# A change to a kernel

A Trainium2 kernel in raw Bass. Each change is traced through the code before it is run; then its result is given, and at the end why.

## The inputs

From the reference program:

~~~python
kernel_name = 'mk_recurrent_d1_jaxref_r2_c3c93b'
_drawn_inputs = setup_inputs
def setup_inputs(seed: int=0):
    np.random.seed(seed)
    _w = jnp.asarray
    def _L0_attn_setup():
        import jax, jax.numpy as jnp
        import numpy as np
        B, S, D, O = (8, 1024, 512, 512)
        key = jax.random.key(seed)
        k_in, k_a, k_bc = jax.random.split(key, 3)
        inputs = jax.random.normal(k_in, (B, S, D), dtype=jnp.float32)
        A = jax.random.uniform(k_a, (D,), minval=-0.99, maxval=0.99, dtype=jnp.float32)
        BC = jax.random.normal(k_bc, (D, O), dtype=jnp.float32) / D
        return {'inputs': inputs, 'A': A, 'BC': BC}
    _L0_attn_in = _L0_attn_setup()
    def _L0_ffn_setup():
        import jax, jax.numpy as jnp
        import numpy as np
        B, S, H, E = (2, 4096, 512, 8)
        SCALE = 0.5
        key = jax.random.key(seed)
        k1, k2 = jax.random.split(key)
        x = jax.random.normal(k1, (B, S, H), dtype=jnp.float32)
        gate_w = jax.random.normal(k2, (E, H), dtype=jnp.float32) * 0.02
        coeff = SCALE * (1.0 + 0.05 * jnp.arange(E, dtype=jnp.float32))
        expert_w = coeff[:, None, None] * jnp.eye(H, dtype=jnp.float32)
        return {'x': x, 'gate_w': gate_w, 'expert_w': expert_w}
    _L0_ffn_in = _L0_ffn_setup()
    _d = {'L0_attn_inputs': _L0_attn_in['inputs'], 'L0_attn_A': _L0_attn_in['A'], 'L0_attn_BC': _L0_attn_in['BC'], 'L0_ffn_gate_w': _L0_ffn_in['gate_w'], 'L0_ffn_expert_w': _L0_ffn_in['expert_w']}
    _x0 = _d['L0_attn_inputs']
    _d['L0_attn_inputs'] = jax.random.normal(jax.random.fold_in(jax.random.key(seed), 1), (4, 2048, 512), dtype=_x0.dtype)
    del _x0
    return _d
def setup_inputs(seed=0):
    import zlib
    import numpy as np
    out = dict(_drawn_inputs(seed))
    spreads = {}
    factors = {}
    for name, (base, spread) in spreads.items():
        noise = np.random.default_rng([zlib.crc32(name.encode()), seed]).standard_normal(out[name].shape)
        drawn = base * np.exp(spread * noise) if base else spread * noise
        out[name] = jnp.asarray(drawn.astype(out[name].dtype))
    for name, factor in factors.items():
        out[name] = (out[name] * factor).astype(out[name].dtype)
    return out
~~~

## The kernel

This version passes the check below. Parts that the changes do not touch are left out, as marked.

~~~python
from contextlib import ExitStack
import numpy as np
import concourse.bass as bass
from concourse import mybir
ALU = mybir.AluOpType
ACT = mybir.ActivationFunctionType
AX = mybir.AxisListType
F32 = mybir.dt.float32
F32R = mybir.dt.float32r
BF16 = mybir.dt.bfloat16
I32 = mybir.dt.int32
P = 128
EPS = 1e-5
def bass_recurrent_routed(nc, x_in, a_in, bc_in, gate_in, expert_in, out):
    BATCH, SEQ, D = x_in.shape
    E = gate_in.shape[0]
    O = bc_in.shape[1]
    TOKENS = BATCH * SEQ
    CH = D // P
    TPG = 2
    GT = TPG * P
    GROUPS = TOKENS // GT
    GPB = SEQ // GT
    BLOCKS = E * CH
    TILES = TOKENS // P + E - 1
    XR = 4
    WR = 2
    RR = 6
    OR = 3
    LOOPS = TILES // RR - 1
    PAD = 16
    ROW = D + O + PAD
    LINE = 8
    COLS = P // CH
    TROWS = E * TOKENS // P + 8
    FILL = 320
    PLANNED = -(-TILES // 16) * 16
    LATE = 1
    FIRST = 3
    SPLIT = 2
    TAIL = GROUPS - 3
    SIDE = 2
    Q = 32
    LAST = (GROUPS - 1) % 2
    EMPTY = TOKENS
    assert D == O and BLOCKS == GROUPS and CH == 4 and WR == 2 and GPB % 4 == 0 and GROUPS % 4 == 0
    rows = nc.dram_tensor("token_rows", (TOKENS, ROW), F32).ap()
    table = nc.dram_tensor("slot_table", (TROWS, P * LINE), I32).ap()
    table_flat = table.rearrange("r (q w) -> (r q) w", w=LINE)
    table_fill = table.rearrange("r q -> (r q)").rearrange("(p n f) -> p n f", p=P, f=FILL)
    x_flat = x_in.rearrange("b s d -> (b s) d")
    x_g = x_flat.rearrange("(g t p) d -> g p t d", p=P, t=TPG)
    rows_g = rows.rearrange("(g t p) d -> g p t d", p=P, t=TPG)
    out_flat = out.rearrange("b s d -> (b s) d")
    w_e = expert_in.rearrange("e (f i r) (j q) -> e f j r i q", i=CH, r=Q, q=P)
    with ExitStack() as ctx:
        def sb(name, shape, dt):
            return ctx.enter_context(nc.sbuf_tensor(name, shape, dt))
        def sem(name):
            return ctx.enter_context(nc.semaphore(name))
# ... lines 61 to 68 left out
        SIZES = {"x": XR * TPG * D, "hs": 2 * CH * GT, "s": 2 * TPG * (O + PAD), "w": WR * D}
        work = sb("work", [P, sum(SIZES.values())], F32)
        at = dict(zip(SIZES, np.cumsum([0, *SIZES.values()]).tolist()))
        def part(start, *shape):
            flat = work[:, start:start + int(np.prod(shape))]
            names = "abcd"[:len(shape)]
            if len(shape) == 1:
                return flat
            return flat.rearrange(f"p ({' '.join(names)}) -> p {' '.join(names)}", **dict(zip(names, shape)))
        x_sb = part(at["x"], XR, TPG, D)
        hs = part(at["hs"], 2, CH, GT)
        s_out = part(at["s"], 2, TPG, O + PAD)
        w_stage = part(at["w"], WR, D)
        hs_hi = [split[:, v, 0, :].rearrange("p (c n) -> p c n", c=CH) for v in range(2)]
        hs_lo = [split[:, v, 1, :].rearrange("p (c n) -> p c n", c=CH) for v in range(2)]
        gate_raw = work[0:E, at["hs"] + CH * GT:at["hs"] + CH * GT + D]
        bc_raw = part(at["s"], CH, O)
        empty_ids = w_lo[:, BLOCKS - 2:, :].rearrange("p b d -> p (b d)")[:, 0:FILL].bitcast(I32)
# ... lines 87 to 90 left out
        slot_tok = part(plan_at, TILES).bitcast(I32)
        assert plan_at >= at["w"] and plan_at + TILES <= sum(SIZES.values())
        blk_i = part(4 * ROW, P * LINE).bitcast(I32).rearrange("p (q w) -> p q w", w=LINE)
# ... lines 94 to 96 left out
        blk_f = plan[:, 0:P]
        past = plan[0:1, P:P + TILES * E].rearrange("p (j e) -> p j e", e=E)
        e_row_f = plan[0:1, P + TILES * E:sums_at]
        def sums(i, n=1):
            return plan[:, sums_at + i * E:sums_at + (i + n) * E]
# ... lines 102 to 113 left out
        HEAD = (RR - 1, RR - 3)
# ... lines 115 to 118 left out
        before = sb("before", [P, P], BF16)
# ... lines 120 to 140 left out
        placed = sb("placed", [P, TPG, E], F32)
# ... lines 142 to 149 left out
        def bank(name, n=1):
            return ctx.enter_context(nc.psum_tensor(name, [P, n, 512], F32))
        ps_xt = bank("ps_xt", 2)
        ps_s = bank("ps_s", 4)
        ps_gate = bank("ps_gate")
        ps_w = bank("ps_w")
        xt_ps = ps_xt[:, :, :].rearrange("p a b -> p (a b)").rearrange("p (c n) -> p c n", c=CH)
        USED = (CH - 1) * COLS + E
# ... lines 158 to 164 left out
        slot_ps = ps_gate[:, 0, TPG * P:TPG * P + P]
# ... lines 166 to 184 left out
        blk_loaded = sem("blk_loaded")
# ... lines 186 to 208 left out
        hi_done = sem("hi_done")
        lo_done = sem("lo_done")
# ... lines 211 to 217 left out
        gate_step = sem("gate_step")
        onehot_ready = sem("onehot_ready")
        seen_ready = sem("seen_ready")
        rank_done = sem("rank_done")
# ... lines 222 to 231 left out
        blk_f_ready = sem("blk_f_ready")
        slot_turned = sem("slot_turned")
        slot_tok_ready = sem("slot_tok_ready")
# ... lines 235 to 243 left out
        def rounds(U, it, c, ring):
            return (U // ring) * it + c // ring
        def wait(engine, semaphore, count):
            if not (isinstance(count, int) and count <= 0):
                engine.wait_ge(semaphore, count)
        def block_of(whole, e, c):
            f = c % CH
            return whole[:, bass.ds(CH * (e + c // CH), CH), f * P:(f + 1) * P]
        @block.sync
        def _(sp):
            def load_x(it, c):
                nc.sync.dma_start(x_sb[:, c % XR], x_g[4 * it + c]).then_inc(x_loaded[c % XR], 16)
            def next_x(it, c):
                sp.wait_ge(xt_done, 4 * it + c + 1)
                load_x(it, c + XR)
            def copy_x(it, c):
                nc.sync.dma_start(rows_g[4 * it + c][:, :, 0:D], x_g[4 * it + c]).then_inc(x_copied, 16)
            def store_x(it, c):
                sp.wait_ge(x_loaded[c % XR], 16 * (rounds(4, it, c, XR) + 1))
                nc.sync.dma_start(rows_g[4 * it + c][:, :, 0:D], x_sb[:, c % XR]).then_inc(x_stored[c % XR], 16)
            def store_s(it, c):
                sp.wait_ge(s_taken, TPG * (4 * it + c + 1))
                sp.wait_ge(mv_taken, 4 * it + c + 1)
                nc.sync.dma_start(rows_g[4 * it + c][:, :, D:D + O + PAD], s_out[:, c % 2]).then_inc(s_stored[c % 2], 16)
            def load_w(it, c):
                wait(sp, wt_done, 4 * it + c - WR + 1)
                for j in range(CH):
                    nc.sync.dma_start(w_stage[Q * j:Q * (j + 1), c % WR].rearrange("r (i q) -> r i q", i=CH),
                                      w_e[it + c // CH, c % CH, j]).then_inc(w_loaded[c % WR], 16)
# ... lines 273 to 294 left out
            for c in range(GROUPS - 4, GROUPS):
# ... lines 296 to 299 left out
                if c < GROUPS - 1:
                    store_s(0, c)
            sp.wait_ge(mv_taken, GROUPS)
            for t in range(TPG):
                sp.wait_ge(s_taken, TPG * (GROUPS - 1) + t + 1)
                nc.sync.dma_start(rows_g[GROUPS - 1][:, t, D:D + O + PAD], s_out[:, LAST, t]).then_inc(s_stored[LAST], 16)
        @block.gpsimd
        def _(pool):
# ... lines 308 to 315 left out
            nc.gpsimd.iota(prio[:, :, :], [[0, TPG], [-1, E]], base=E, channel_multiplier=0,
                           allow_small_or_imprecise_dtypes=True).then_inc(const_ready, 1)
            nc.gpsimd.iota(e_base[:, :, :], [[0, TPG], [TOKENS // P, E]], base=0, channel_multiplier=0,
                           allow_small_or_imprecise_dtypes=True).then_inc(const_ready, 1)
            nc.gpsimd.iota(j_col[:, :], [[0, 1]], base=0, channel_multiplier=1,
                           allow_small_or_imprecise_dtypes=True).then_inc(const_ready, 1)
            nc.gpsimd.iota(token_id[:, :, :, :], [[GT, 2], [P, TPG], [0, LINE]], base=-2 * GT,
                           channel_multiplier=1).then_inc(const_ready, 1)
            nc.gpsimd.memset(gate_col[:, :, :], 0.0).then_inc(const_ready, 1)
            nc.gpsimd.iota(j_first[:, :], [[1, FIRST]], base=0, channel_multiplier=0,
                           allow_small_or_imprecise_dtypes=True).then_inc(const_ready, 1)
            nc.gpsimd.iota(slot_first[:, :], [[P, FIRST]], base=0, channel_multiplier=1,
                           allow_small_or_imprecise_dtypes=True).then_inc(const_ready, 1)
            nc.gpsimd.iota(j_row[:, :], [[1, TILES]], base=0, channel_multiplier=0,
                           allow_small_or_imprecise_dtypes=True).then_inc(const_ready, 1)
            pool.wait_ge(const_ready, 15)
            nc.gpsimd.affine_select(out=ident[:, :], in_=ident[:, :], compare_op=ALU.not_equal, fill=1.0,
# ... lines 333 to 335 left out
            pool.wait_ge(const_ready, 17)
            def add_identity(it, c):
                f = Q * (c % CH)
                w = w_stage[:, c % WR, 0:Q]
                diagonal = bass.AP(w.tensor, w.offset, [w.ap[0], (P + Q, CH), (1, Q)])
                pool.wait_ge(w_loaded[c % WR], 16 * CH * (rounds(4, it, c, WR) + 1))
                nc.gpsimd.tensor_tensor(diagonal, diagonal, ident[:, f:f + Q].unsqueeze(1).to_broadcast([P, CH, Q]),
                                        ALU.add).then_inc(w_ready, 1)
            def count(it, c):
                pool.wait_ge(onehot_ready, 4 * it + c + 1)
                wait(pool, rank_done, 4 * it + c)
                wait(pool, seen_ready, 4 * it + c)
                nc.gpsimd.tensor_tensor(seen[:, (c + 1) % 2], seen[:, c % 2], onehot[:, c % 2],
                                        ALU.add).then_inc(seen_ready, 1)
            def low_part(it, c):
                pool.wait_ge(hi_done, 4 * it + c + 1)
                wait(pool, s_done, TPG * (4 * it + c - 1))
                nc.gpsimd.tensor_tensor(hs_lo[c % 2], hs[:, c % 2], hs_hi[c % 2],
                                        ALU.subtract).then_inc(lo_done, 1)
            def next_ids(it, c):
                v = c % 2
                wait(pool, id_stored[v], 32 * rounds(4, it, c, 2))
                pool.wait_ge(shift_ready, 4 * it + c + 1)
                nc.gpsimd.tensor_copy(token_id[:, v, :, 1:3].bitcast(F32), mv[:, c % 4])
                nc.gpsimd.tensor_tensor(token_id[:, v, :, 0:1], token_id[:, v, :, 0:1],
                                        id_step[:, 0:1].unsqueeze(1).to_broadcast([P, TPG, 1]),
                                        ALU.add).then_inc(id_ready, 1)
            def scatter_ids(it, c):
                u = c % 4
                pool.wait_ge(table_empty, 16)
                pool.wait_ge(id_ready, 4 * it + c + 1)
                pool.wait_ge(slot_ready, 4 * it + c + 1)
                for t in range(TPG):
                    nc.gpsimd.indirect_dma_start(
                        out=table_flat, out_offset=bass.IndirectOffsetOnAxis(ap=slot_id[:, u, t:t + 1], axis=0),
                        in_=token_id[:, c % 2, t], in_offset=None,
                        bounds_check=E * TOKENS - 1, oob_is_err=False).then_inc(id_stored[c % 2], 16)
            pool.wait_ge(bc_loaded, 16)
            nc.gpsimd.tensor_copy(bc_hi[:, SIDE:], bc_raw[:, SIDE:]).then_inc(bc_last_hi, 1)
            low_part(0, 0)
            pool.wait_ge(bc_lo_done, 2)
            nc.gpsimd.memset(s_out[:, :, :, O + 2:], 0.0).then_inc(pad_ready, 1)
            next_ids(0, 0)
            add_identity(0, 0)
            def group(it, c):
                count(it, c)
                low_part(it, c + 1)
                next_ids(it, c + 1)
                scatter_ids(it, c)
                add_identity(it, c + 1)
            for c in range(TAIL):
                group(0, c)
            count(0, TAIL)
            scatter_ids(0, TAIL)
            low_part(0, TAIL + 1)
            count(0, TAIL + 1)
            next_ids(0, TAIL + 1)
            scatter_ids(0, TAIL + 1)
            next_ids(0, TAIL + 2)
            scatter_ids(0, TAIL + 2)
            add_identity(0, TAIL + 1)
            add_identity(0, TAIL + 2)
            for v in range(2):
                pool.wait_ge(id_stored[v], 32 * (GROUPS // 2))
            def first_ids(j):
                pool.wait_ge(slot2_ready, 1)
                nc.gpsimd.indirect_dma_start(
                    out=ids2[:, j], out_offset=None, in_=table_flat,
                    in_offset=bass.IndirectOffsetOnAxis(ap=slot2[:, j:j + 1], axis=0),
                    bounds_check=TROWS * P - 1, oob_is_err=False).then_inc(ids2_loaded[j], 16)
            def all_ids():
                pool.wait_ge(blk_row_ready, 1)
                pool.wait_ge(lo_done, GROUPS)
                nc.gpsimd.indirect_dma_start(
                    out=blk_i[0:PLANNED].rearrange("p q w -> p (q w)"), out_offset=None, in_=table,
                    in_offset=bass.IndirectOffsetOnAxis(ap=blk_row[0:PLANNED, 0:1], axis=0),
                    bounds_check=TROWS - 1, oob_is_err=False).then_inc(blk_loaded, 16)
            def gather(it, c):
                u = c % RR
                n = RR * it + c
                pool.wait_ge(x_copied, 16 * (XR - 1))
                for v in range(XR):
                    pool.wait_ge(x_stored[v], 16 * (GROUPS // XR - (1 if v < XR - 1 else 0)))
                if n in HEAD:
                    pool.wait_ge(xn2_ready, HEAD.index(n) + 1)
                if n < FIRST:
                    pool.wait_ge(ids2_loaded[n], 16)
                    tok = ids2[:, n, 0:1]
                else:
                    pool.wait_ge(slot_tok_ready, 1)
                    wait(pool, o_ready, n - RR + 1)
                    tok = slot_tok[:, n:n + 1]
                nc.gpsimd.indirect_dma_start(
                    out=row_sb[:, u], out_offset=None, in_=rows,
                    in_offset=bass.IndirectOffsetOnAxis(ap=tok, axis=0),
                    bounds_check=TOKENS - 1, oob_is_err=False).then_inc(row_loaded[u], 16)
            def gather_head(c):
                pool.wait_ge(lo_done, GROUPS)
                pool.wait_ge(ids2_loaded[c], 16)
                nc.gpsimd.indirect_dma_start(
                    out=head[c], out_offset=None, in_=x_flat,
                    in_offset=bass.IndirectOffsetOnAxis(ap=ids2[:, c, 0:1], axis=0),
                    bounds_check=TOKENS - 1, oob_is_err=False).then_inc(head_loaded[c], 16)
            def scatter(it, c):
                u = c % OR
                n = RR * it + c
                pool.wait_ge(slot_tok_ready, 1)
                pool.wait_ge(o_ready, n + 1)
                nc.gpsimd.indirect_dma_start(
                    out=out_flat, out_offset=bass.IndirectOffsetOnAxis(ap=slot_tok[:, n:n + 1], axis=0),
                    in_=o_sb[:, u], in_offset=None,
                    bounds_check=TOKENS - 1, oob_is_err=False).then_inc(out_stored[u], 16)
            first_ids(0)
            first_ids(1)
            gather_head(0)
            first_ids(2)
            gather_head(1)
            all_ids()
            for v in range(2):
                pool.wait_ge(s_stored[v], 16 * (GROUPS // 2 + (TPG - 1 if v == LAST else 0)))
            gather(0, 0)
            gather(0, 2)
            gather(0, 1)
            for c in range(3, RR):
                gather(0, c)
            for c in range(TILES):
                scatter(0, c)
                if c + RR < TILES:
                    gather(0, c + RR)
            for u in range(OR):
                pool.wait_ge(out_stored[u], 16 * len(range(u, TILES, OR)))
        @block.scalar
        def _(act):
            def root(it, c):
                act.wait_ge(var_ready, 4 * it + c + 1)
                wait(act, shift_ready, 4 * it + c)
                nc.scalar.activation(std2[:, :], mv[:, c % 4, :, 1], ACT.Sqrt, bias=eps_col[:, 0:1],
                                     scale=4.0).then_inc(std_ready, 1)
            def normalise(it, c, t):
                if t == 0:
                    wait(act, x_stored[c % XR], 16 * (rounds(4, it, c, XR) - (1 if c % XR < XR - 1 else 0) + 1))
                    act.wait_ge(shift_ready, 4 * it + c + 1)
                xt = x_sb[:, c % XR, t]
                nc.scalar.activation(xt, xt, ACT.Identity, bias=shift[:, c % 2, t:t + 1],
                                     scale=mv[:, c % 4, t, 1:2]).then_inc(xn_ready, 1)
            def copy_tail(it, c):
                act.wait_ge(xt_done, 4 * it + c + 1)
                wait(act, part_done, 4 * it + c)
                nc.scalar.copy(xnt[:, CH // 2:], xt_ps[:, CH // 2:]).then_inc(xnt_tail, 1)
            def copy_head(it, c):
                act.wait_ge(scan_done, CH * (4 * it + c) + CH // 2)
                nc.scalar.copy(xnt[:, :CH // 2], xt_ps[:, :CH // 2]).then_inc(xnt_head, 1)
            def copy_parts(it, c):
                act.wait_ge(part_done, 4 * it + c + 1)
                wait(act, score_done, 4 * it + c)
                nc.scalar.copy(score_sb[:, :], part_ps).then_inc(part_copied, 1)
            def high_part(it, c):
                act.wait_ge(scan_done, CH * (4 * it + c + 1))
                wait(act, s_done, TPG * (4 * it + c - 1))
                nc.scalar.copy(hs_hi[c % 2], hs[:, c % 2]).then_inc(hi_done, 1)
            def block_high(it, c):
                act.wait_ge(wt_done, 4 * it + c + 1)
                nc.scalar.copy(block_of(w_hi, it, c), w_turned).then_inc(w_hi_done, 1)
            def take_mv(it, c):
                v = c % 2
                wait(act, s_stored[v], 16 * rounds(4, it, c, 2))
                nc.scalar.copy(s_out[:, v, :, O:O + 2], mv[:, c % 4]).then_inc(mv_taken, 1)
            def take_half(it, c, t):
                v = c % 2
                act.wait_ge(s_done, TPG * (4 * it + c) + t + 1)
                nc.scalar.copy(s_out[:, v, t, 0:O], ps_s[:, 2 * v + t, :]).then_inc(s_taken, 1)
            def take_s(it, c):
                take_mv(it, c)
                for t in range(TPG):
                    take_half(it, c, t)
# ... lines 511 to 526 left out
            root(0, 2)
            def group(it, c, start=False):
                if not start:
                    block_high(0, c - 1)
                copy_tail(it, c + 1)
                copy_head(it, c + 1)
                if not start:
                    take_s(it, c - 1)
                if start:
                    copy_parts(0, 1)
                high_part(it, c + 1)
                normalise(it, c + 2, 0)
                if not start:
                    copy_parts(it, c + 1)
                normalise(it, c + 2, 1)
                root(it, c + 3)
            for c in range(TAIL):
                group(0, c, start=(c == 0))
            block_high(0, TAIL - 1)
            copy_tail(0, TAIL + 1)
            for t in range(TPG):
                normalise(0, TAIL + 2, t)
            copy_head(0, TAIL + 1)
            copy_parts(0, TAIL + 1)
            copy_tail(0, TAIL + 2)
            block_high(0, TAIL)
            high_part(0, TAIL + 1)
            take_s(0, TAIL - 1)
            copy_head(0, TAIL + 2)
            copy_parts(0, TAIL + 2)
            take_s(0, TAIL)
            high_part(0, TAIL + 2)
            take_mv(0, TAIL + 1)
            take_mv(0, TAIL + 2)
            for t in range(TPG):
                take_half(0, TAIL + 1, t)
            block_high(0, TAIL + 1)
            block_high(0, TAIL + 2)
            for t in range(TPG):
                take_half(0, TAIL + 2, t)
            act.wait_ge(root_loaded, 1)
            nc.scalar.activation(warm[:, :], eps_col[:, 0:1], ACT.Silu).then_inc(silu_loaded, 1)
            def high_x2(it, c):
                act.wait_ge(x2_done, RR * it + c + 1)
                wait(act, z_done, RR * it + c - 1)
                nc.scalar.copy(x2_hi[c % 2], x2_ps[c % 2]).then_inc(x2_hi_done, 1)
            def silu(it, c):
                act.wait_ge(z_done, RR * it + c + 1)
                wait(act, prod_done, RR * it + c - 1)
                nc.scalar.activation(g_ps[c % 2], z_ps[c % 2], ACT.Silu).then_inc(silu_done, 1)
            high_x2(0, 0)
            high_x2(0, 1)
            for c in range(TILES):
                silu(0, c)
                if c + 2 < TILES:
                    high_x2(0, c + 2)
        @block.vector
        def _(dve):
            U = GPB
            def statistics(it, c, start=False):
                if start:
                    dve.wait_ge(x_first, 16)
                else:
                    dve.wait_ge(x_loaded[c % XR], 16 * (rounds(U, it, c, XR) + 1))
                for t in range(TPG):
                    if start and t == 1:
                        dve.wait_ge(x_loaded[0], 16)
                    last = nc.vector.bn_stats(stats[:, t, :], x_sb[:, c % XR, t])
                last.then_inc(stats_done, 1)
            def variance(it, c):
                for t in range(TPG):
                    last = nc.vector.bn_aggr(mv[:, c % 4, t], stats[:, t, :])
                last.then_inc(var_ready, 1)
            def scan(it, c, between=False):
                n = U * it + c
                v = c % 2
                dve.wait_ge(xt_done, n + 1)
                wait(dve, lo_done, n - 1)
                wait(dve, scan_done, CH * n)
                for k in range(CH):
                    if k == CH // 2:
                        if between:
                            place(it, c - 1, 0)
                            place(it, c - 1, 1)
                        dve.wait_ge(xnt_tail, n + 1)
                    start = 0.0 if c % GPB == 0 else hs[:, 1 - v, k, GT - 1:GT]
                    nc.vector.tensor_tensor_scan(hs[:, v, k, :], a_col[:, k:k + 1].to_broadcast([P, GT]),
                                                 xt_ps[:, k, :], start, ALU.mult, ALU.add).then_inc(scan_done, 1)
# ... lines 615 to 636 left out
            def place(it, c, step):
                n = U * it + c
                u = c % 4
                if step == 0:
                    dve.wait_ge(rank_done, n + 1)
                    nc.vector.tensor_tensor(placed[:, :, :], rank_ps, onehot[:, c % 2], ALU.mult).then_inc(gate_step, 1)
                else:
                    dve.wait_ge(gate_step, 5 * n + 5)
                    wait(dve, id_stored[c % 2], 32 * (rounds(U, it, c, 2) - 1))
                    with nc.allow_low_precision(reason="one whole number below 2**24 and zeros: the sum is exact"):
                        nc.vector.tensor_reduce(slot_id[:, u], placed[:, :, :], AX.X, ALU.add).then_inc(slot_ready, 1)
            def route(it, c, ahead, behind=True):
                n = U * it + c
                v = c % 2
                if ahead:
                    deviation(it, c + 2, 0)
                dve.wait_ge(score_done, n + 1)
                if behind:
                    place(it, c - 1, 0)
                points = bank_score if n < 3 or n > TAIL else score
                order = bank_score if n > TAIL else ranked
                nc.vector.tensor_reduce(points[:, :, :], score_ps.rearrange("p t k e -> p t e k"), AX.X,
                                        ALU.add).then_inc(gate_step, 1)
                if behind:
                    place(it, c - 1, 1)
                dve.wait_ge(gate_step, 5 * n + 1)
                nc.vector.tensor_reduce(top[:, :], points[:, :, :], AX.X, ALU.max).then_inc(gate_step, 1)
                if ahead:
                    deviation(it, c + 2, 1)
                dve.wait_ge(gate_step, 5 * n + 2)
                for t in range(TPG):
                    last = nc.vector.scalar_tensor_tensor(order[:, t], points[:, t], top[:, t:t + 1],
                                                          prio[:, t], ALU.is_equal, ALU.mult)
                last.then_inc(gate_step, 1)
                if ahead:
                    deviation(it, c + 2, 2)
                dve.wait_ge(gate_step, 5 * n + 3)
                nc.vector.tensor_reduce(first[:, :], order[:, :, :], AX.X, ALU.max).then_inc(gate_step, 1)
                if ahead:
                    deviation(it, c + 2, 3)
                dve.wait_ge(gate_step, 5 * n + 4)
                wait(dve, rank_done, n - 1)
                wait(dve, seen_ready, n - 1)
                for t in range(TPG):
                    last = nc.vector.tensor_scalar(onehot[:, v, t], order[:, t], first[:, t:t + 1], None,
                                                   ALU.is_equal)
                last.then_inc(onehot_ready, 1)
                if ahead:
                    deviation(it, c + 2, 4)
            def turn_w(c):
                dve.wait_ge(w_ready, c + 1)
                wait(dve, w_lo_done, c)
                nc.vector.transpose(w_blocks, w_stage[:, c % WR].rearrange("p (i k r) -> p i k r", i=CH, r=Q)
                                    ).then_inc(wt_done, 1)
            def block_low(it, c):
                n = U * it + c
                dve.wait_ge(w_hi_done, n + 1)
                nc.vector.tensor_tensor(block_of(w_lo, U // CH * it, c), w_turned, block_of(w_hi, U // CH * it, c),
                                        ALU.subtract).then_inc(w_lo_done, 1)
            for c in range(2):
                statistics(0, c, start=(c == 0))
# ... lines 698 to 703 left out
            dve.wait_ge(a_loaded, 16)
            scan(0, 0)
            for step in range(5):
                deviation(0, 1, step)
            dve.wait_ge(bc_hi_done, 1)
            nc.vector.tensor_tensor(bc_lo[:, :SIDE], bc_raw[:, :SIDE], bc_hi[:, :SIDE],
                                    ALU.subtract).then_inc(bc_lo_done, 1)
            dve.wait_ge(bc_last_hi, 1)
            nc.vector.tensor_tensor(bc_lo[:, SIDE:], bc_raw[:, SIDE:], bc_hi[:, SIDE:],
                                    ALU.subtract).then_inc(bc_lo_done, 1)
            statistics(0, 2)
            dve.wait_ge(stats_done, 3)
            variance(0, 2)
            route(0, 0, False, behind=False)
            def group(it, c, start=False):
                scan(it, c + 1)
                if not start:
                    block_low(0, c - 1)
                if start:
                    for step in range(5):
                        deviation(0, 2, step)
                statistics(it, c + 3)
                dve.wait_ge(stats_done, U * it + c + 4)
                wait(dve, mv_taken, U * it + c)
                wait(dve, id_ready, U * it + c)
                dve.sem_inc(mv_free, 1)
                variance(it, c + 3)
                turn_w(c)
                route(it, c + 1, True)
            for c in range(TAIL):
                group(0, c, start=(c == 0))
            dve.wait_ge(table_empty, 16)
            scan(0, TAIL + 1)
            block_low(0, TAIL - 1)
            turn_w(TAIL)
            route(0, TAIL + 1, False)
            scan(0, TAIL + 2, between=True)
            route(0, TAIL + 2, False, behind=False)
            place(0, TAIL + 2, 0)
            nc.vector.tensor_scalar(tile_i[:, 0], count_ps, float(P - 1), None, ALU.add).then_inc(plan_step, 1)
            place(0, TAIL + 2, 1)
            def step(ins, k):
                ins.then_inc(plan_step, 1)
                dve.wait_ge(plan_step, k)
            dve.wait_ge(plan_step, 1)
            step(nc.vector.tensor_scalar(tile_i[:, 1], tile_i[:, 0], P.bit_length() - 1, None,
                                         ALU.logical_shift_right), 2)
            step(nc.vector.tensor_copy(tile_f[:, :], tile_i[:, 1]), 3)
            step(nc.vector.tensor_tensor_scan(tile_cum[:, :], ones_f[:, :], tile_f[:, :], 0.0, ALU.mult, ALU.add), 4)
            step(nc.vector.tensor_tensor(
                done2, tile_cum[:, :].unsqueeze(1).to_broadcast([P, FIRST, E]),
                j_first[:, :].unsqueeze(2).to_broadcast([P, FIRST, E]), ALU.is_le), 5)
            nc.vector.tensor_reduce(pick2[:, 0], done2, AX.X, ALU.add)
            step(nc.vector.tensor_tensor(done2_n, done2, tile_f[:, :].unsqueeze(1).to_broadcast([P, FIRST, E]),
                                         ALU.mult), 6)
            step(nc.vector.tensor_reduce(pick2[:, 1], done2_n, AX.X, ALU.add), 7)
            step(nc.vector.scalar_tensor_tensor(pick2[:, 2], pick2[:, 0], float(TOKENS // P), pick2[:, 1], ALU.mult,
                                                ALU.subtract), 8)
            nc.vector.scalar_tensor_tensor(slot2, pick2[:, 2], float(P), slot_first[:, :], ALU.mult,
                                           ALU.add).then_inc(slot2_ready, 1)
            step(nc.vector.tensor_scalar(done[:, :], tile_cum[:, :], j_col[:, 0:1], None, ALU.is_le), 9)
            nc.vector.tensor_reduce(pick[:, 0:1], done[:, :], AX.X, ALU.add)
            step(nc.vector.tensor_tensor(done_n[:, :], done[:, :], tile_f[:, :], ALU.mult), 10)
            step(nc.vector.tensor_reduce(pick[:, 1:2], done_n[:, :], AX.X, ALU.add), 11)
            step(nc.vector.tensor_scalar(pick[:, 2:3], pick[:, 0:1], float(TOKENS // P), j_col[:, 0:1],
                                         ALU.mult, ALU.add), 12)
            nc.vector.tensor_tensor(blk_row[:, :], pick[:, 2:3], pick[:, 1:2], ALU.subtract).then_inc(blk_row_ready, 1)
            step(nc.vector.tensor_tensor(
                past, tile_cum[0:1, :].unsqueeze(1).to_broadcast([1, TILES, E]),
                j_row[:, :].unsqueeze(2).to_broadcast([1, TILES, E]), ALU.is_le), 13)
            step(nc.vector.tensor_reduce(e_row_f[:, :], past, AX.X, ALU.add), 14)
            nc.vector.tensor_scalar(e_row[:, :], e_row_f[:, :], float(E - 1), None, ALU.min).then_inc(e_row_ready, 1)
            dve.wait_ge(hi_done, GROUPS)
            dve.wait_ge(lo_done, GROUPS - 1)
            nc.vector.tensor_tensor(hs_lo[LAST], hs[:, LAST], hs_hi[LAST], ALU.subtract).then_inc(lo_done, 1)
            for c in range(TAIL, GROUPS):
                block_low(0, c)
                if c + 1 < GROUPS:
                    turn_w(c + 1)
            def normalise(it, c):
                if c < SPLIT:
                    x, shift_by = head[c], ids2[:, c, 1:3].bitcast(F32)
                    dve.wait_ge(head_loaded[c], 16)
                    dve.wait_ge(s_stored[c], 16 * (GROUPS // 2 + (TPG - 1 if c == LAST else 0)))
                else:
                    x, shift_by = row_sb[:, c % RR, 0:D], row_sb[:, c % RR, D + O:D + O + 2]
                    dve.wait_ge(row_loaded[c % RR], 16 * (rounds(RR, it, c, RR) + 1))
                wait(dve, x2_done, RR * it + c - 1)
                nc.vector.tensor_scalar(xn2[:, c % 2].rearrange("p (k j q) -> p j k q", k=CH, q=Q),
                                        x.rearrange("p (j k q) -> p j k q", k=CH, q=Q),
                                        shift_by[:, 0:1], shift_by[:, 1:2],
                                        ALU.subtract, ALU.mult).then_inc(xn2_ready, 1)
            def low_x2(it, c):
                dve.wait_ge(x2_hi_done, RR * it + c + 1)
                nc.vector.tensor_tensor(x2_lo[c % 2], x2_ps[c % 2], x2_hi[c % 2],
                                        ALU.subtract).then_inc(x2_lo_done, 1)
            def product(it, c):
                dve.wait_ge(silu_done, RR * it + c + 1)
                wait(dve, out_stored[c % OR], 16 * rounds(RR, it, c, OR))
                if c < SPLIT:
                    dve.wait_ge(row_loaded[c], 16)
                nc.vector.tensor_tensor(o_sb[:, c % OR], row_sb[:, c % RR, D:D + O], g_ps[c % 2],
                                        ALU.mult).then_inc(prod_done, 1)
            def residual(it, c):
                dve.wait_ge(prod_done, RR * it + c + 1)
                nc.vector.tensor_tensor(o_sb[:, c % OR], o_sb[:, c % OR], row_sb[:, c % RR, 0:D],
                                        ALU.add).then_inc(o_ready, 1)
            def tile(it, c, ahead=3):
                if ahead >= 3:
                    normalise(it, c + 3)
                if ahead >= 2:
                    low_x2(it, c + 2)
                product(it, c)
                residual(it, c)
            normalise(0, 0)
            low_x2(0, 0)
            dve.wait_ge(blk_loaded, 16)
            nc.vector.tensor_copy(blk_f[0:PLANNED], blk_i[0:PLANNED, :, 0]).then_inc(blk_f_ready, 1)
            normalise(0, 1)
            dve.wait_ge(slot_turned, 1)
            nc.vector.tensor_copy(slot_tok[:, :], slot_ps[:, 0:TILES]).then_inc(slot_tok_ready, 1)
            low_x2(0, 1)
            normalise(0, 2)
            for c in range(TILES):
                tile(0, c, ahead=TILES - 1 - c)
        @block.tensor
        def _(pe):
            pe.wait_ge(const_ready, 17)
            def turn_x(it, c):
                wait(pe, scan_done, CH * (4 * it + c))
                wait(pe, xnt_head, 4 * it + c)
                for t in range(TPG):
                    pe.wait_ge(xn_ready, TPG * (4 * it + c) + t + 1)
                    for k in range(CH):
                        last = nc.tensor.transpose(xt_ps[:, k, t * P:(t + 1) * P],
                                                   x_sb[:, c % XR, t, k * P:(k + 1) * P], ident[:, :])
                last.then_inc(xt_done, 1)
            def score_parts(it, c, placed=False):
                pe.wait_ge(xnt_tail, 4 * it + c + 1)
                pe.wait_ge(xnt_head, 4 * it + c + 1)
                wait(pe, slot_ready, 4 * it + c - (0 if placed else 1))
                wait(pe, onehot_ready, 4 * it + c)
                for k in range(CH):
                    last = nc.tensor.matmul(part_ps[k * COLS:(k + 1) * COLS], gate_col[:, k], xnt[:, k],
                                            start=True, stop=True)
                last.then_inc(part_done, 1)
            def scores(it, c):
                pe.wait_ge(part_copied, 4 * it + c + 1)
                for t in range(TPG):
                    last = nc.tensor.transpose(turned_ps[:, t, 0:USED], score_sb[0:USED, t * P:(t + 1) * P],
                                               ident[0:USED, 0:USED])
                last.then_inc(score_done, 1)
            def ranks(it, c, counted=False):
                pe.wait_ge(onehot_ready, 4 * it + c + 1)
                wait(pe, seen_ready, 4 * it + c)
                wait(pe, slot_ready, 4 * it + c)
                nc.tensor.matmul(rank_ps, ones[:, :], e_base[:, :, :], start=True, stop=False)
                for i in range(TPG):
                    nc.tensor.matmul(rank_ps, ones[:, :], seen[:, c % 2, i].unsqueeze(1).to_broadcast([P, TPG, E]),
                                     start=False, stop=False)
                for t in range(1, TPG):
                    for i in range(t):
                        nc.tensor.matmul(rank_ps[:, t], ones[:, :], onehot[:, c % 2, i], start=False, stop=False)
                last = nc.tensor.matmul(rank_ps, before[:, :], onehot[:, c % 2], start=False, stop=True)
                if counted:
                    for i in range(TPG):
                        nc.tensor.matmul(count_ps, ones[:, :], seen[:, c % 2, i], start=(i == 0), stop=False)
                    for i in range(TPG):
                        last = nc.tensor.matmul(count_ps, ones[:, :], onehot[:, c % 2, i], start=False,
                                                stop=(i == TPG - 1))
                last.then_inc(rank_done, 1)
            def product_hi(it, c, t, first=False, part=range(CH)):
                v = c % 2
                if t == 0:
                    pe.wait_ge(hi_done, 4 * it + c + 1)
                    wait(pe, s_taken, TPG * (4 * it + c - 1))
                for k in part:
                    if first and t == 0 and k % SIDE == 0:
                        pe.wait_ge(bc_lo_done, k // SIDE + 1)
                    left = hs_hi[v][:, k, t * P:(t + 1) * P]
                    nc.tensor.matmul(ps_s[:, 2 * v + t], left, bc_hi[:, k], start=(k == 0), stop=False)
                    nc.tensor.matmul(ps_s[:, 2 * v + t], left, bc_lo[:, k], start=False, stop=False)
            def product_lo(it, c, t):
                v = c % 2
                pe.wait_ge(lo_done, 4 * it + c + 1)
                for k in range(CH):
                    last = nc.tensor.matmul(ps_s[:, 2 * v + t], hs_lo[v][:, k, t * P:(t + 1) * P], bc_hi[:, k],
                                            start=False, stop=(k == CH - 1))
                last.then_inc(s_done, 1)
            def keep_warm(idle_bank, times):
                for _ in range(times):
                    nc.tensor.transpose(idle_bank[:, 0:P], ident[:, :], ident[:, :])
# ... lines 896 to 903 left out
            pe.wait_ge(gate_ready, 1)
            score_parts(0, 0)
            scores(0, 0)
            def group(it, c, first=False):
                if first:
                    product_hi(it, c, 0, first=(c == 0))
                    turn_x(it, c + 1)
                    product_hi(it, c, 1)
                    product_lo(it, c, 0)
                    score_parts(it, c + 1)
                else:
                    turn_x(it, c + 1)
                    product_hi(it, c, 0)
                    product_hi(it, c, 1)
                    score_parts(it, c + 1)
                    product_lo(it, c, 0)
                product_lo(it, c, 1)
                scores(it, c + 1)
                ranks(it, c)
            for c in range(4):
                group(0, c, first=(c < 2))
            with pe.Fori(1, GROUPS // 4 - 1) as it:
                for c in range(4):
                    group(it, c)
            group(0, TAIL - 1)
            a, b, c = TAIL, TAIL + 1, TAIL + 2
            turn_x(0, b)
            product_hi(0, a, 0)
            ranks(0, a)
            product_lo(0, a, 0)
            score_parts(0, b)
            turn_x(0, c)
            scores(0, b)
            product_hi(0, a, 1)
            ranks(0, b)
            product_lo(0, a, 1)
            product_hi(0, b, 0, part=range(1))
            score_parts(0, c, placed=True)
            product_hi(0, b, 0, part=range(1, 2))
            scores(0, c)
            product_hi(0, b, 0, part=range(2, CH))
            product_hi(0, b, 1, part=range(1))
            ranks(0, c, counted=True)
            product_hi(0, b, 1, part=range(1, CH))
            product_lo(0, b, 0)
            product_lo(0, b, 1)
            product_hi(0, c, 0)
            product_hi(0, c, 1)
            product_lo(0, c, 0)
            product_lo(0, c, 1)
            def stay_busy(times):
                for _ in range(times):
                    nc.tensor.matmul(x2_ps[1], w_hi[:, 0, 0:P], w_hi[:, 0], start=True, stop=True)
            stay_busy(18)
            def turn_x2(it, c):
                v = c % 2
                pe.wait_ge(xn2_ready, RR * it + c + 1)
                wait(pe, x2_lo_done, RR * it + c - 1)
                for k in range(CH):
                    last = nc.tensor.transpose(x2_ps[v][:, k * P:(k + 1) * P], xn2[:, v, k * P:(k + 1) * P],
                                               ident[:, :])
                last.then_inc(x2_done, 1)
            def turn_slots():
                pe.wait_ge(blk_f_ready, 1)
                nc.tensor.transpose(slot_ps[:, 0:PLANNED], blk_f[0:PLANNED],
                                    ident[0:PLANNED, 0:PLANNED]).then_inc(slot_turned, 1)
            def expert(it, c, e):
                v = c % 2
                pe.wait_ge(x2_lo_done, RR * it + c + 1)
                wait(pe, silu_done, RR * it + c - 1)
                for k in range(CH):
                    hi, lo = x2_hi[v][:, k * P:(k + 1) * P], x2_lo[v][:, k * P:(k + 1) * P]
                    wh, wl = w_hi[:, e * CH + k], w_lo[:, e * CH + k]
                    nc.tensor.matmul(z_ps[v], hi, wh, start=(k == 0), stop=False)
                    nc.tensor.matmul(z_ps[v], hi, wl, start=False, stop=False)
                    last = nc.tensor.matmul(z_ps[v], lo, wh, start=False, stop=(k == CH - 1))
                    if isinstance(it, int) and it + c < FIRST and k == CH - 3:
                        turn_x2(0, c + 1)
                    if isinstance(it, int) and it + c == 0 and k == CH - 2:
                        turn_slots()
                last.then_inc(z_done, 1)
            def tile(it, c, ahead=True):
                e = nc.tensor.value_load(e_row[0:1, bass.ds(RR * it + c, 1)], min_val=0, max_val=E - 1)
                if ahead:
                    turn_x2(it, c + 1)
                expert(it, c, e)
            pe.wait_ge(e_row_ready, 1)
            pe.wait_ge(w_lo_done, BLOCKS)
            turn_x2(0, 0)
            stay_busy(6)
            for c in range(RR):
                tile(0, c, ahead=c >= FIRST)
            with pe.Fori(1, LOOPS) as it:
                for c in range(RR):
                    tile(it, c)
            for c in range(RR * LOOPS, TILES):
                tile(0, c, ahead=c + 1 < TILES)
_INS = ["L0_attn_inputs", "L0_attn_A", "L0_attn_BC", "L0_ffn_gate_w", "L0_ffn_expert_w"]
def kernel(**inputs):
    import numpy as _np
    import concourse.bacc as _bacc
    from concourse import mybir as _mybir
    from concourse.bass_utils import run_bass_kernel_spmd as _run
    nc = _bacc.Bacc("TRN2", target_bir_lowering=False, num_devices=1)
    arrays, args = {}, []
    for name in _INS:
        a = _np.ascontiguousarray(inputs[name])
        arrays[f"in_{name}_dram"] = a
        args.append(nc.dram_tensor(f"in_{name}_dram", a.shape, _mybir.dt.from_np(a.dtype), kind="ExternalInput").ap())
    shape = inputs["L0_attn_inputs"].shape
    out = nc.dram_tensor("out_0_dram", shape, _mybir.dt.float32, kind="ExternalOutput").ap()
# ... lines 1015 to 1018 left out
~~~

## The check

Each version is built for the chip and then run in the instruction-level simulator with its race detector on. The run must end, and the outputs must be finite and agree with the reference within bounds. A version can fail by a data race, a semaphore race, a deadlock, NaN or inf, wrong values, a read of memory that it has not written, or a refusal by the build. The simulator fills memory that was never written with NaN and refuses most reads of bytes that still belong to an earlier tile. The race detector takes semaphore waits and drains, with what follows from them, as order. Queue order serves between TensorE's matmuls and transposes, except in the row-tile case below; on another engine it does not order a compute instruction's write after an earlier compute instruction's read, whatever the distance. It also counts as data races, when nothing orders them, two engines on one PSUM bank and 32-partition quadrant, reads included; two matmuls from different row tiles of one tiling mode into one bank and quadrant; and two Pool instructions in which different Q7 cores both read or both write the same 16 partitions, the cores being counted from each operand's start partition. A wait on an engine's compute instruction covers its earlier compute instructions. Most reads of SBUF or PSUM bytes last written under another tensor's name are refused, padding included.

## Change 1, to the kernel above

~~~diff
--- before.py
+++ after.py
@@ -36,7 +36,8 @@
     FILL = 320
     PLANNED = -(-TILES // 16) * 16
     LATE = 1
-    FIRST = 3
+    FIRST = 2
+    MID = 3
     SPLIT = 2
     TAIL = GROUPS - 3
     SIDE = 2
@@ -386,14 +387,13 @@
             for c in range(TAIL):
                 group(0, c)
             count(0, TAIL)
+            next_ids(0, TAIL + 1)
+            add_identity(0, TAIL + 1)
             scatter_ids(0, TAIL)
-            low_part(0, TAIL + 1)
             count(0, TAIL + 1)
-            next_ids(0, TAIL + 1)
+            next_ids(0, TAIL + 2)
             scatter_ids(0, TAIL + 1)
-            next_ids(0, TAIL + 2)
             scatter_ids(0, TAIL + 2)
-            add_identity(0, TAIL + 1)
             add_identity(0, TAIL + 2)
             for v in range(2):
                 pool.wait_ge(id_stored[v], 32 * (GROUPS // 2))
@@ -446,11 +446,10 @@
                     in_=o_sb[:, u], in_offset=None,
                     bounds_check=TOKENS - 1, oob_is_err=False).then_inc(out_stored[u], 16)
             first_ids(0)
+            all_ids()
+            gather_head(0)
             first_ids(1)
-            gather_head(0)
-            first_ids(2)
             gather_head(1)
-            all_ids()
             for v in range(2):
                 pool.wait_ge(s_stored[v], 16 * (GROUPS // 2 + (TPG - 1 if v == LAST else 0)))
             gather(0, 0)
@@ -557,13 +556,13 @@
             take_s(0, TAIL)
             high_part(0, TAIL + 2)
             take_mv(0, TAIL + 1)
+            block_high(0, TAIL + 1)
             take_mv(0, TAIL + 2)
             for t in range(TPG):
                 take_half(0, TAIL + 1, t)
-            block_high(0, TAIL + 1)
+            take_half(0, TAIL + 2, 0)
             block_high(0, TAIL + 2)
-            for t in range(TPG):
-                take_half(0, TAIL + 2, t)
+            take_half(0, TAIL + 2, 1)
             act.wait_ge(root_loaded, 1)
             nc.scalar.activation(warm[:, :], eps_col[:, 0:1], ACT.Silu).then_inc(silu_loaded, 1)
             def high_x2(it, c):
@@ -733,11 +732,12 @@
             for c in range(TAIL):
                 group(0, c, start=(c == 0))
             dve.wait_ge(table_empty, 16)
-            scan(0, TAIL + 1)
+            scan(0, TAIL + 1, between=True)
             block_low(0, TAIL - 1)
             turn_w(TAIL)
-            route(0, TAIL + 1, False)
+            route(0, TAIL + 1, False, behind=False)
             scan(0, TAIL + 2, between=True)
+            block_low(0, TAIL)
             route(0, TAIL + 2, False, behind=False)
             place(0, TAIL + 2, 0)
             nc.vector.tensor_scalar(tile_i[:, 0], count_ps, float(P - 1), None, ALU.add).then_inc(plan_step, 1)
@@ -761,6 +761,7 @@
                                                 ALU.subtract), 8)
             nc.vector.scalar_tensor_tensor(slot2, pick2[:, 2], float(P), slot_first[:, :], ALU.mult,
                                            ALU.add).then_inc(slot2_ready, 1)
+            turn_w(TAIL + 1)
             step(nc.vector.tensor_scalar(done[:, :], tile_cum[:, :], j_col[:, 0:1], None, ALU.is_le), 9)
             nc.vector.tensor_reduce(pick[:, 0:1], done[:, :], AX.X, ALU.add)
             step(nc.vector.tensor_tensor(done_n[:, :], done[:, :], tile_f[:, :], ALU.mult), 10)
@@ -768,18 +769,18 @@
             step(nc.vector.tensor_scalar(pick[:, 2:3], pick[:, 0:1], float(TOKENS // P), j_col[:, 0:1],
                                          ALU.mult, ALU.add), 12)
             nc.vector.tensor_tensor(blk_row[:, :], pick[:, 2:3], pick[:, 1:2], ALU.subtract).then_inc(blk_row_ready, 1)
+            for c in range(TAIL + 1, GROUPS):
+                dve.wait_ge(hi_done, c + 1)
+                dve.wait_ge(lo_done, c)
+                nc.vector.tensor_tensor(hs_lo[c % 2], hs[:, c % 2], hs_hi[c % 2], ALU.subtract).then_inc(lo_done, 1)
+            block_low(0, TAIL + 1)
+            turn_w(TAIL + 2)
             step(nc.vector.tensor_tensor(
                 past, tile_cum[0:1, :].unsqueeze(1).to_broadcast([1, TILES, E]),
                 j_row[:, :].unsqueeze(2).to_broadcast([1, TILES, E]), ALU.is_le), 13)
             step(nc.vector.tensor_reduce(e_row_f[:, :], past, AX.X, ALU.add), 14)
             nc.vector.tensor_scalar(e_row[:, :], e_row_f[:, :], float(E - 1), None, ALU.min).then_inc(e_row_ready, 1)
-            dve.wait_ge(hi_done, GROUPS)
-            dve.wait_ge(lo_done, GROUPS - 1)
-            nc.vector.tensor_tensor(hs_lo[LAST], hs[:, LAST], hs_hi[LAST], ALU.subtract).then_inc(lo_done, 1)
-            for c in range(TAIL, GROUPS):
-                block_low(0, c)
-                if c + 1 < GROUPS:
-                    turn_w(c + 1)
+            block_low(0, TAIL + 2)
             def normalise(it, c):
                 if c < SPLIT:
                     x, shift_by = head[c], ids2[:, c, 1:3].bitcast(F32)
@@ -815,13 +816,13 @@
                     low_x2(it, c + 2)
                 product(it, c)
                 residual(it, c)
+            dve.wait_ge(blk_loaded, 16)
+            nc.vector.tensor_copy(blk_f[0:PLANNED], blk_i[0:PLANNED, :, 0]).then_inc(blk_f_ready, 1)
+            dve.wait_ge(slot_turned, 1)
+            nc.vector.tensor_copy(slot_tok[:, :], slot_ps[:, 0:TILES]).then_inc(slot_tok_ready, 1)
             normalise(0, 0)
             low_x2(0, 0)
-            dve.wait_ge(blk_loaded, 16)
-            nc.vector.tensor_copy(blk_f[0:PLANNED], blk_i[0:PLANNED, :, 0]).then_inc(blk_f_ready, 1)
             normalise(0, 1)
-            dve.wait_ge(slot_turned, 1)
-            nc.vector.tensor_copy(slot_tok[:, :], slot_ps[:, 0:TILES]).then_inc(slot_tok_ready, 1)
             low_x2(0, 1)
             normalise(0, 2)
             for c in range(TILES):
@@ -945,16 +946,16 @@
             product_hi(0, b, 1, part=range(1))
             ranks(0, c, counted=True)
             product_hi(0, b, 1, part=range(1, CH))
+            product_hi(0, c, 0)
+            product_hi(0, c, 1)
             product_lo(0, b, 0)
             product_lo(0, b, 1)
-            product_hi(0, c, 0)
-            product_hi(0, c, 1)
             product_lo(0, c, 0)
             product_lo(0, c, 1)
             def stay_busy(times):
                 for _ in range(times):
                     nc.tensor.matmul(x2_ps[1], w_hi[:, 0, 0:P], w_hi[:, 0], start=True, stop=True)
-            stay_busy(18)
+            stay_busy(13)
             def turn_x2(it, c):
                 v = c % 2
                 pe.wait_ge(xn2_ready, RR * it + c + 1)
@@ -977,10 +978,8 @@
                     nc.tensor.matmul(z_ps[v], hi, wh, start=(k == 0), stop=False)
                     nc.tensor.matmul(z_ps[v], hi, wl, start=False, stop=False)
                     last = nc.tensor.matmul(z_ps[v], lo, wh, start=False, stop=(k == CH - 1))
-                    if isinstance(it, int) and it + c < FIRST and k == CH - 3:
+                    if isinstance(it, int) and it + c < MID and k == CH - 3:
                         turn_x2(0, c + 1)
-                    if isinstance(it, int) and it + c == 0 and k == CH - 2:
-                        turn_slots()
                 last.then_inc(z_done, 1)
             def tile(it, c, ahead=True):
                 e = nc.tensor.value_load(e_row[0:1, bass.ds(RR * it + c, 1)], min_val=0, max_val=E - 1)
@@ -989,10 +988,12 @@
                 expert(it, c, e)
             pe.wait_ge(e_row_ready, 1)
             pe.wait_ge(w_lo_done, BLOCKS)
+            turn_slots()
+            stay_busy(5)
             turn_x2(0, 0)
             stay_busy(6)
             for c in range(RR):
-                tile(0, c, ahead=c >= FIRST)
+                tile(0, c, ahead=c >= MID)
             with pe.Fori(1, LOOPS) as it:
                 for c in range(RR):
                     tile(it, c)
~~~

### Trace

1. The hunks in order, with TOKENS=8192, GROUPS=32, TAIL=29, TILES=71, PLANNED=80.
- `FIRST` 3→2, new `MID`=3: shapes of `j_first`, `slot_first`, `done2`, `pick2`, `slot2`, `ids2`.
- Pool tail: `low_part(0,30)` removed; `next_ids` and `add_identity(0,30)` moved earlier.
- Pool gathers: `all_ids` moved up, `first_ids(2)` removed.
- Scalar tail: `block_high(30)`, `block_high(31)` moved among the `take_mv`/`take_half` calls.
- Vector tail: `scan(0,30)` gets `between=True`, route 30 gets `behind=False`, `block_low(29)` moves up.
- Vector plan: `turn_w(30)`, both low parts, `block_low(30)` and `turn_w(31)` are interleaved.
- Vector phase two: `blk_f` and `slot_tok` come before `normalise(0,0)`.
- Tensor tail: `product_hi(c)` comes before `product_lo(b)`; 13 warm matmuls.
- Tensor phase two: `turn_slots` moves before `turn_x2(0,0)`; `MID` replaces `FIRST` in the lookahead tests.

2. `FIRST`=2. Who supplies the token ids of tile 2? `gather(0,2)` now takes the else branch: `slot_tok_ready >= 1` and column 2 of `slot_tok`. `first_ids` runs for 0 and 1, which match `SPLIT`=2 and `gather_head(0/1)`. Transposes for tiles 1, 2 and 3 come inside `expert` of tiles 0, 1 and 2; `ahead=c >= MID` starts at 3. No transpose is duplicated or lost.

3. Pool ids. `next_ids(30)` waits `id_stored[0] >= 32*15`=480, the even groups 0..28, all scattered already. `next_ids(31)` waits 480 on slot 1, groups 1..29; `scatter_ids(29)` precedes it. `scatter_ids(30)` reads slot 0 and is untouched by the write to slot 1. Closed.

4. Low parts. Pool's last is `low_part(29)`, so `lo_done`=30. `scan(31)` waits `lo_done >= 30`, which is reachable. Vector then waits (`hi_done` 31, `lo_done` 30) and (32, 31). May `hs_lo[0]` be overwritten? `high_part(30)` waited for `s_done >= 58`, all products of group 28, and Vector inherits that through `hi_done`. For 31 the count is 60, group 29. Tensor finishes `product_lo(29)` with `lo_done` 30. No cycle.

5. Weight chain. `turn_w(30)` needs `w_ready` 31 and `w_lo_done` 30. `block_low(29)` needs `w_hi_done` 30, which Scalar gives before `high_part(30)`, and its `copy_tail(31)` needs only scan 30 done. `block_low(30)` needs `w_hi_done` 31, after `high_part(31)` and `take_mv(30)`; neither needs low part 30. `block_high(31)` follows `take_half(31,0)`, `s_done` 63, which needs `lo_done` 32, and both low parts precede `turn_w(31)`. `load_w(31)` needs `wt_done` 30 from `turn_w(29)`. No deadlock.

6. Tensor product reorder. Group 30 uses `ps_s` banks 0 and 1, group 31 banks 2 and 3. Open accumulations stay in separate banks, and `s_taken >= 60` is group 29 taken, which Scalar does before it needs anything of group 30. Closed.

7. `all_ids` waits `lo_done` 32. `blk_i` occupies columns 4160..5184 of `work`, inside `hs` (4096..8192 or less), whose last raw reads are the low parts. Vector's `blk_f` copy waits `blk_loaded`; Tensor's `turn_slots` follows `w_lo_done` 32, which Vector supplies earlier. `slot_turned` then releases `slot_tok`, and gathers 3 and 5 wait `xn2_ready` 2 and 1 later. No cycle.

8. Correction to step 7: `hs` takes 2·4·256=2048 columns, so it spans 4096..6144; `blk_i` is still inside it.

9. `scan(0,30,between=True)`. Counts first: after route 29 `gate_step`=149; `place(29,0)` makes 150, and `place(29,1)` waits 5·29+5=150. Route 30 then waits 151 onward. The counts agree.

10. What orders the new `place(29,0)` read of `rank_ps` with Tensor? It waits only `rank_done >= 30`. Tensor order is `turn_x(b)`, `product_hi(a,0)`, `ranks(0,a)`, `product_lo(a,0)`, `score_parts(0,b)`. So the rank matmuls are complete, yet `score_parts(30)` can follow while the read runs.

11. Do the waits of `score_parts(0,b)` hold it back? With `placed=False`, `slot_ready >= 29` covers places 0..28 only. `onehot_ready >= 30` is route 29, already past. `xnt_tail >= 31` follows `xt_done` 31 and `part_done` 30. `xnt_head >= 31` follows `scan_done >= 122`, the first two scans of group 30, issued before `place(29,0)`. None includes that read.

12. Before the change, `place(29,0)` sat in route 30 after `score_done >= 31`, hence after `score_parts(30)` and `scores(30)`. The next rank write, `ranks(b)`, waited on `slot_ready` 30 and `onehot_ready` 31. For group 31, the other scan with a place inside, the call is `score_parts(0,c,placed=True)`, waiting `slot_ready >= 31`. The call for b did not get this.

13. Do `part_ps` and `rank_ps` share a bank? Their definitions are left out. `ps_xt` holds `xt_ps` and `ps_s` holds the products, which leaves `ps_gate` and `ps_w`. The `slot_ready` wait in `score_parts` fits a shared bank: that function overwrites neither `placed` nor `slot_id`. The Trainium skill's PSUM page says any two engines touching one bank and quadrant collide, reads included and at disjoint columns. `part_ps` covers all four quadrants through k·32. Scalar's `copy_parts(30)` is likewise unordered with the Vector read.

14. Weighing. Deadlock, counts, operand lifetimes and ids close. The earliest fault is the unordered `rank_ps` read by `place(29,0)` against Tensor's `score_parts(30)`, in the tail of phase one. Only the unseen bank placement leaves doubt. The forecast is a data race by PSUM bank conflict.

Verdict before the run: it fails with a data race (chance of passing: 10 in 100).

### Result

The version failed with a data race.

~~~text
PsumBankConflict: PSUM bank conflict (core 0): PE WRITE(ps_gate) and the earlier DVE READ(ps_gate) both use PSUM bank 6, partitions 0-31, and nothing orders them: the earlier instruction is DVE instruction #738 and engine PE is only synchronized with DVE instructions through #737.
Prior Instruction I-4947 : DVE TensorTensor wait:S[rank_done]>=30 out=[dt.float32@placed_set:[[16, 128], [1, 16]]] in=[dt.float32@ps_gate_set+104:[[512, 128], [1, 16]], dt.bfloat16@onehot_set+16:[[32, 128], [1, 16]]] op=AluOpType.mult  update:S[gate_step]++1
Current Instruction I-6470 :  PE Matmult wait:S[onehot_ready]>=30 out=[dt.float32@ps_gate_set+256:[[512, 32], [1, 256]]] in=[dt.float32@xnt_set:[[1024, 128], [1, 256]], dt.float32@gate_col_set:[[128, 128], [1, 32]]] start_tensor_calc=True stop_tensor_calc=True tile_size=(128, 32) tile_position=(0, 0) 
~~~

## Trying a fix

Step 10 already found this fault. The prior DVE TensorTensor, `rank_done` >= 30, is `place(29,0)` reading ps_gate+104; the current PE Matmult, `onehot_ready` >= 30, is `score_parts(0, b)` writing ps_gate+256. PE knows DVE through #737, not #738. The call needs `slot_ready` 30, as `c` already has.

~~~diff
--- before.py
+++ after.py
@@ -933,5 +933,5 @@
             ranks(0, a)
             product_lo(0, a, 0)
-            score_parts(0, b)
+            score_parts(0, b, placed=True)
             turn_x(0, c)
             scores(0, b)
~~~

With `placed=True` the call waits `slot_ready` >= 30, which `place(29,1)` gives after waiting `gate_step` 150, so the read has ended. Vector issues it inside `scan(0, 30)` before waiting `xnt_tail` 31, and needs only `rank_done` 30, which `ranks(0, a)` gives earlier on Tensor; no cycle appears. Scalar's `copy_parts` follows through `part_done`. Left-out placements behind the moved `turn_slots` and `stay_busy(5)` remain the main risk of a hidden second fault. Chance of passing: 80 in 100.

The patched version passed the check.

The run confirms the wait cures the fault in the simulator; the patched version was not run on a chip. It gives up the overlap of `score_parts(0, b)` with both halves of place 29. The forecast's "needs only `rank_done` 30" is false: `place(29, 1)` also waits for `gate_step` 150 and `id_stored[1]` >= 416. "as `c` already has" is loose: `c` waits for `slot_ready` 31. No hunk was tested alone.

## Why change 1 failed

The deciding rule, from the check and the Trainium skill's PSUM page, is that two engines may not use one bank and quadrant when nothing orders them, even at disjoint columns. Before the change, `score_done` >= 31 put the place after the `score_parts` write, and `slot_ready` in `ranks` held back the next write. On a chip an overlap raises `PSUM_COLLISION` and can corrupt the read; whether this pair overlaps in time is not run.

The trace in hindsight. The forecast was right, by the true cause. Steps 10 and 11 decided it: `slot_ready` 29, `onehot_ready` 30, `xnt_tail` 31 and `xnt_head` 31 all leave the read uncovered. Step 13 rested on left-out definitions of `part_ps` and `rank_ps`; the message settles that they share a bank. Its side claim, `copy_parts(30)` unordered with the Vector read, also follows from the code. The patched version closes it, because `part_done` 31 now comes after `slot_ready` 30. Two reasons in the closed doubts are false. Step 5 says that `copy_tail(31)` needs only scan 30 done. It waits for `xt_done` 32 and `part_done` 31, and `turn_x` of group 31 waits for `xnt_head` 31 and `xn_ready` 64 besides the scans. Step 6 says that Scalar takes group 29 before it needs anything of group 30. Ahead of `take_s(0, TAIL)` stand `high_part(0, TAIL + 1)`, which needs the scans of group 30, and `copy_parts(0, TAIL + 2)`, which needs `score_parts` of group 31. Only the products of group 30 are needed later. Neither makes a cycle, and the patched version, which keeps those edits, passes.

To carry over. When a PSUM read is moved earlier on one engine, recompute the waits at or ahead of each other engine's next access to that bank and quadrant, other columns and reads included, and check that one of them follows the read, directly or through another engine; an offset such as `0 if placed else 1` may have to move with the read.
